# A change to a kernel

A Trainium2 kernel in Tile for eight cores. Each change is traced through the code before it is run; then its result is given, and at the end why.

## The inputs

From the reference program:

~~~python
kernel_name = 'mk_cond_seq_d1_seqx_r2_4a9d24'
~~~

The reference program's inputs, by name, type and shape, before any split over the cores:

~~~text
x: bfloat16 [2, 2048, 512]
cond_1024: bfloat16 [2, 512]
L0_cond_w_scale: bfloat16 [512, 512]
L0_cond_w_offset: bfloat16 [512, 512]
L0_cond_wq: bfloat16 [512, 512]
L0_cond_wk: bfloat16 [512, 512]
L0_cond_wv: bfloat16 [512, 512]
L0_cond_wo: bfloat16 [512, 512]
L0_cond_mlp_ln_scale: bfloat16 [512]
L0_cond_w1: bfloat16 [512, 2048]
L0_cond_w2: bfloat16 [2048, 512]
~~~

## The kernel

This version passes the check below. Parts that the changes do not touch are left out, as marked.

~~~python
import numpy as np
from concourse import mybir
import concourse.bass as bass
AF = mybir.ActivationFunctionType
OP = mybir.AluOpType
AX = mybir.AxisListType
f32 = mybir.dt.float32
bf16 = mybir.dt.bfloat16
f16 = mybir.dt.float16
L, D, NH, KD, MLP = 2048, 512, 16, 32, 2048
NT = L // 128
NCH = 4
SC = float(1.0 / np.sqrt(512.0))
SHIFT = 70.0
# ... lines 15 to 21 stand in the diff
def _rope_tables():
    inv = (10000.0 ** (-np.arange(0, KD, 2, dtype=np.float32) / KD)).astype(np.float32)
    ang = np.arange(L, dtype=np.float32)[:, None] * inv[None, :]
    c, s = np.cos(ang), np.sin(ang)
    cos = np.tile(np.repeat(c, 2, axis=1).T, (4, 1))
    sin = np.tile(np.stack([-s, s], axis=2).reshape(L, KD).T, (4, 1))
    tab = np.stack([cos, sin], axis=1).astype(np.float16)
    return np.ascontiguousarray(tab.reshape(128, 2, NCH, 512).transpose(2, 0, 1, 3))
def _exact_path(tc, ins, out, rope_dram, ident_dram, mask_dram):
    nc = tc.nc
    x, cond = ins["x"], ins["cond_1024"]
    wv3 = lambda nm: ins[nm][:, :].rearrange("(k p) c -> p k c", p=128)
    with (
        tc.sbuf_pool(name="xc", bufs=1) as cp,
        tc.sbuf_pool(name="xw", bufs=2) as wp,
        tc.psum_pool(name="xp", bufs=1) as pp,
    ):
        ident = cp.tile([128, 128], f16, name="xident")
        nc.sync.dma_start(ident[:], ident_dram[:, :])
        identb = cp.tile([128, 128], bf16, name="xidentb")
        nc.vector.tensor_copy(identb[:], ident[:])
        mask = cp.tile([128, 4], f32, name="xmask")
        nc.sync.dma_start(mask[:], mask_dram[:, :])
        nhalf = cp.tile([128, 1], f32, name="xnhalf")
        nc.vector.memset(nhalf[:], -0.5)
        lnw = cp.tile([128, 4], bf16, name="xlnw")
        nc.sync.dma_start(lnw[:], ins["L0_cond_mlp_ln_scale"][:].rearrange("(k p) -> p k", p=128))
        hT = cp.tile([128, 4, L], f16, name="xhT")
        qk = [cp.tile([128, 4, L], f16, name=f"xqk{m}") for m in range(2)]
        Vx = cp.tile([128, NT, 512], bf16, name="xV")
        qm = cp.tile([128, L], f16, name="xqm")
        yall = hT[:].rearrange("p k l -> p (k l)").rearrange("p (t c) -> p t c", c=512)
        def stats(xin):
            st = wp.tile([128, 6], f32, name="xst", tag="xst")
            nc.vector.bn_stats(st[:], xin)
            mv = wp.tile([128, 2], f32, name="xmv", tag="xmv")
            nc.vector.bn_aggr(mv[:], st[:])
            ve = wp.tile([128, 1], f32, name="xve", tag="xve")
            nc.vector.tensor_scalar(ve[:], mv[:, 1:2], EPS, None, OP.add)
            rs = wp.tile([128, 1], f32, name="xrs", tag="xrs")
            nc.gpsimd.tensor_tensor(rs[:], ve[:], nhalf[:], OP.pow)
            return mv, rs
        def transposed(src, idt, dt, dst):
            tp = pp.tile([128, 4, 128], dt, name="xtp", tag="xb", bufs=2)
            for k in range(4):
                nc.tensor.transpose(tp[:, k, :], src[:, 128 * k:128 * k + 128], idt[:])
            nc.vector.tensor_copy(dst, tp[:])
        with tc.For_i(0, 2) as bb:
            xb = x[bass.ds(bb, 1), :, :].rearrange("o l d -> (o l) d")
            condT = wp.tile([128, 4], bf16, name="xcond", tag="xcond")
            nc.sync.dma_start(condT[:], cond[bass.ds(bb, 1), :].rearrange("o (k p) -> p (o k)", p=128))
            mods = []
            for nm in ("L0_cond_w_scale", "L0_cond_w_offset"):
                w = wp.tile([128, 4, 512], bf16, name="xwm", tag="xwm")
                nc.sync.dma_start(w[:], wv3(nm))
                ps = pp.tile([128, 512], f32, name="xps", tag="xa", bufs=2)
                cb_ = wp.tile([128, 4, 128], bf16, name="xcb", tag="xcb")
                nc.vector.tensor_copy(cb_[:], condT[:].unsqueeze(2).to_broadcast([128, 4, 128]))
                for k in range(4):
                    nc.tensor.matmul(ps[:], cb_[:, k, :], w[:, k, :], start=(k == 0), stop=(k == 3))
                md = wp.tile([128, 512], f32, name="xmd", tag=f"xmd{len(mods)}", bufs=1)
                nc.vector.tensor_copy(md[:], ps[:])
                mods.append(md)
            with tc.For_i(0, NT) as t:
                xt = wp.tile([128, 512], bf16, name="xxt", tag="xxt")
                nc.sync.dma_start(xt[:], xb[bass.ds(t * 128, 128), :])
                mv, rs = stats(xt[:])
                h = wp.tile([128, 512], f32, name="xh", tag="xh")
                nc.vector.tensor_scalar(h[:], xt[:], mv[:, 0:1], rs[:], OP.subtract, OP.mult)
                nc.vector.tensor_tensor(h[:], h[:], mods[0][:], OP.mult)
                h16 = wp.tile([128, 512], f16, name="xh16", tag="xh16")
                nc.vector.tensor_tensor(h16[:], h[:], mods[1][:], OP.add)
                transposed(h16, ident, f16, hT[:, :, bass.ds(t * 128, 128)])
            for m, nm in enumerate(("L0_cond_wq", "L0_cond_wk")):
                w = wp.tile([128, 4, 512], bf16, name="xwm", tag="xwm")
                nc.sync.dma_start(w[:], wv3(nm))
                wB = wp.tile([128, 4, 512], bf16, name="xwB", tag="xwB", bufs=1)
                for hh in range(2):
                    nc.vector.tensor_copy(wB[:].rearrange("p k (i h) -> p k i h", h=2)[:, :, :, hh],
                                          w[:].rearrange("p k (i h) -> p k i h", h=2)[:, :, :, 1 - hh])
                with tc.For_i(0, NCH) as j:
                    rp = wp.tile([128, 2, 512], f16, name="xrp", tag="xrp")
                    nc.sync.dma_start(rp[:], rope_dram[bass.ds(j, 1), :, :, :].rearrange("o p a f -> (o p) a f"))
                    for cb in range(4):
                        ts = []
                        for i, ww in enumerate((w, wB)):
                            ps = pp.tile([128, 512], f32, name="xps", tag="xa", bufs=2)
# ... lines 109 to 112 left out
                            ts.append(tt)
                        nc.vector.tensor_tensor(qk[m][:, cb, bass.ds(j * 512, 512)], ts[0][:], ts[1][:], OP.add)
            w = wp.tile([128, 4, 512], bf16, name="xwm", tag="xwm")
            nc.sync.dma_start(w[:], wv3("L0_cond_wv"))
            with tc.For_i(0, NT) as t:
                ps = pp.tile([128, 512], f32, name="xps", tag="xa", bufs=2)
# ... lines 119 to 121 left out
            with tc.For_i(0, 4) as cb:
                with tc.For_i(0, 4) as hh:
# ... lines 124 to 126 left out
                    with tc.For_i(0, NT) as qt:
                        S = pp.tile([128, L], f32, name="xS", tag="xS", bufs=1)
                        for j in range(4):
                            nc.tensor.matmul(S[:, 512 * j:512 * j + 512], qm[:, bass.ds(qt * 128, 128)],
                                             qk[1][:, bass.ds(cb, 1), 512 * j:512 * j + 512].rearrange("p o l -> p (o l)"), start=True, stop=True)
                        mx = wp.tile([128, 1], f32, name="xmx", tag="xmx")
                        nc.vector.reduce_max(mx[:], S[:], axis=AX.X)
                        nm_ = wp.tile([128, 1], f32, name="xnm", tag="xnm")
                        nc.vector.tensor_scalar(nm_[:], mx[:], -SC, None, OP.mult)
                        P = wp.tile([128, L], bf16, name="xP", tag="xP")
                        sm = wp.tile([128, 1], f32, name="xsm", tag="xsm")
                        nc.scalar.activation(P[:], S[:], AF.Exp, bias=nm_[:], scale=SC, accum_out=sm[:])
                        PT = wp.tile([128, 16, 128], bf16, name="xPT", tag="xPT")
                        for q4 in range(4):
                            transposed(P[:, 512 * q4:512 * q4 + 512], identb, bf16, PT[:, 4 * q4:4 * q4 + 4, :])
                        yp = pp.tile([128, 512], f32, name="xps", tag="xa", bufs=2)
                        for kt in range(NT):
                            nc.tensor.matmul(yp[:, 0:32], PT[:, kt, :], Vx[:, kt, bass.ds(cb * 128 + hh * 32, 32)], start=(kt == 0), stop=(kt == NT - 1))
                        rc = wp.tile([128, 1], f32, name="xrc", tag="xrc")
                        nc.vector.reciprocal(rc[:], sm[:])
                        nc.vector.tensor_scalar(yall[:, bass.ds(qt, 1), bass.ds(cb * 128 + hh * 32, 32)].rearrange("p o c -> p (o c)"),
# ... lines 148 to 154 left out
            with tc.For_i(0, NT) as t:
# ... lines 156 to 159 left out
                ps = pp.tile([128, 512], f32, name="xps", tag="xa", bufs=2)
# ... lines 161 to 163 left out
                nc.vector.tensor_tensor(x1[:], ps[:], xt[:], OP.add)
# ... lines 165 to 170 left out
                H = pp.tile([128, L], f32, name="xS", tag="xS", bufs=1)
# ... lines 172 to 176 left out
                ps = pp.tile([128, 512], f32, name="xps", tag="xa", bufs=2)
# ... lines 178 to 180 left out
                nc.vector.tensor_tensor(ot[:], ps[:], x1[:], OP.add)
# ... lines 182 to 198 left out
def _fast_path(tc, ins, out, rope_dram, ident_dram, pid, b, g, bad):
    nc = tc.nc
    x, cond = ins["x"], ins["cond_1024"]
    with (
        tc.sbuf_pool(name="const", bufs=1) as cp,
        tc.sbuf_pool(name="work", bufs=2) as wp,
        tc.psum_pool(name="psum", bufs=1) as pp,
    ):
# ... lines 207 to 212 left out
        WA = cp.tile([128, 4, 2, 128], f16, name="WA")
        WB = cp.tile([128, 4, 2, 128], f16, name="WB")
# ... lines 215 to 218 left out
        xT = [xT0[:, :, 0, :, :], xT1[:, :, 0, :, :], xT23[:, :, 0, :, :], xT23[:, :, 1, :, :]]
        rope = [cp.tile([128, 2, 512], f16, name=f"rope{j}") for j in range(4)]
        qT = [cp.tile([128, 2, 512], f16, name=f"qT{j}") for j in range(4)]
        kT = [cp.tile([128, 2, 512], f16, name=f"kT{j}") for j in range(4)]
        V = [cp.tile([128, 4, 4, 33], bf16, name=f"V{j}") for j in range(4)]
# ... lines 224 to 230 left out
        nhalf = cp.tile([128, 4], f32, name="nhalf")
        sane = cp.tile([128, 8], f32, name="sane")
        ones = cp.tile([128, 1], f16, name="ones")
        mpad = [cp.tile([128, 2, 4, 128], f16, name=f"mpad{j}") for j in range(2)]
        mx = cp.tile([128, NCH, 2, 4, 2], f32, name="mx")
        xo = x[:, :, :].rearrange("b (c r t) d -> b c (r t) d", c=NCH, r=8)
        wr = lambda nm: ins[nm][:, bass.ds(g * 128, 128)].rearrange("(k p) c -> p k c", p=128)
        state = {}
        def open_exchange(dst):
            cm = tc.collective(replica_groups=GROUPS, shared_outs=[dst], sems=1)
            state["cm"] = (cm, cm.__enter__(), dst)
        def run_exchange(out_ap, in_ap, between=None, **kw):
            cm, cc, dst = state.pop("cm")
            inc = cc.remote_dma_broadcast_einops(out_ap, in_ap, remote_sem=cc.sems[0], **kw)
            if between is not None:
                between()
            cc.wait_inc(cc.sems[0], inc, acquire=[dst])
            cm.__exit__(None, None, None)
        ET = mybir.EngineType
        order = tc.manual_schedule(engines={ET.PE, ET.Activation, ET.DVE, ET.Pool, ET.SP})
        order.__enter__()
        open_exchange(xT0[:])
        nc.sync.dma_start(xres0[0:64, :], xo[0, 0, bass.ds(pid * 64, 64), :])
        nc.scalar.dma_start(xres0[64:128, :], xo[1, 0, bass.ds(pid * 64, 64), :])
        nc.sync.dma_start(wraw[:, :, 1, :], wr("L0_cond_wk"))
        nc.scalar.dma_start(condT[:], cond[bass.ds(b, 1), :].rearrange("o (k p) -> p (o k)", p=128))
        nc.scalar.dma_start(ident[:], ident_dram[:, :])
        nc.sync.dma_start(wraw[:, :, 0, :], wr("L0_cond_wq"))
        for bb in range(2):
            nc.sync.dma_start(xres13[64 * bb:64 * bb + 64, :, :], xo[bb, 1:4, bass.ds(pid * 64, 64), :].rearrange("c t d -> t c d"))
        nc.sync.dma_start(wsc[:], ins["L0_cond_w_scale"][:, :].rearrange("(k p) c -> p k c", p=128))
        nc.sync.dma_start(wof[:], ins["L0_cond_w_offset"][:, :].rearrange("(k p) c -> p k c", p=128))
        def loads_late():
            nc.sync.dma_start(rope[0][:], rope_dram[0])
            nc.sync.dma_start(wraw[:, :, 2, :], wr("L0_cond_wv"))
            for j in range(1, 4):
                nc.sync.dma_start(rope[j][:], rope_dram[j])
        w2v = ins["L0_cond_w2"][:, :].rearrange("(k p) c -> p k c", p=128)
        def load_wo():
            nc.sync.dma_start(lnw[:], ins["L0_cond_mlp_ln_scale"][:].rearrange("(k p) -> p k", p=128))
            nc.sync.dma_start(wo[:], ins["L0_cond_wo"][:, :].rearrange("(k p) c -> p k c", p=128))
        def load_w1(k):
            nc.sync.dma_start(w1[:, k, :], ins["L0_cond_w1"][128 * k:128 * k + 128, :])
        def load_w2(k):
            nc.sync.dma_start(w2[:, 4 * k:4 * k + 4, :], w2v[:, 4 * k:4 * k + 4, :])
        nc.gpsimd.memset(nhalf[:], -0.5)
        nc.gpsimd.memset(sane[:], 1.0)
        nc.gpsimd.memset(ones[:], 1.0)
        for j in range(1, 4):
            nc.gpsimd.memset(kT[j][:], 1.0)
        warm = wp.tile([128, 128], f16, name="warm", tag="warm", bufs=1)
        nc.vector.memset(warm[:].bitcast(f32), 0.0)
        nc.vector.memset(kT[0][:], 1.0)
        for j in range(4):
            nc.vector.memset(qT[j][:].bitcast(f32), 0.0)
        def swap_pairs(m):
            for h in range(2):
                nc.gpsimd.tensor_copy(wpB[:, :, m, :].rearrange("p k (i h) -> p k i h", h=2)[:, :, :, h],
                                      wraw[:, :, m, :].rearrange("p k (i h) -> p k i h", h=2)[:, :, :, 1 - h])
        def consts_late():
            for j in range(4):
                nc.gpsimd.memset(V[j][:, :, :, 32:33], VS)
            for jj in range(2):
                nc.gpsimd.memset(mpad[jj][:].bitcast(f32), 0.0)
        def ln_stats(xin):
            st = wp.tile([128, 6], f32, name="st", tag="st", bufs=4)
            nc.vector.bn_stats(st[:], xin)
            mv = wp.tile([128, 2], f32, name="mv", tag="mv", bufs=4)
            nc.vector.bn_aggr(mv[:], st[:])
            ve = wp.tile([128, 1], f32, name="ve", tag="ve", bufs=4)
            nc.vector.tensor_scalar(ve[:], mv[:, 1:2], EPS, None, OP.add)
            rs = wp.tile([128, 1], f32, name="rs", tag="rs", bufs=4)
            nc.gpsimd.tensor_tensor(rs[:], ve[:], nhalf[:, 0:1], OP.pow)
            return mv, rs
        def ln_apply(xin, h2, mv, rs):
            nc.vector.tensor_scalar(h2, xin, mv[:, 0:1], rs[:], OP.subtract, OP.mult)
        def share_norm(c, mvrs):
            xh = wp.tile([128, 512], f16, name="xh", tag="xh", bufs=4)
            ln_apply(xres[c], xh[:], *mvrs)
            return xh
# ... lines 311 to 317 stand in the diff
        def share_run(dst, send, between=None):
            run_exchange(dst[:].rearrange("p r c k t -> p r (c k t)"), send[:].rearrange("p b d c k t -> p (b d) (c k t)"),
                         between, rearrange="R p S f -> S p R f")
        def proj_mm(m, j, w, dst):
# ... lines 322 to 329 stand in the diff
        def pad_add(eng, dst, t1, t2, p):
            for jj in range(2):
                h = 2 * p + jj
                eng.tensor_tensor(dst[64 * jj:64 * jj + 32, p, :], t1[32 * h:32 * h + 32, :], t2[32 * h:32 * h + 32, :], OP.add)
        def pad_dma(eng, dst, t1, t2):
            r = wp.tile([128, 512], f16, name="rr", tag="rr", bufs=3)
# ... lines 336 to 342 stand in the diff
        def vproj_part(vp, j, ts):
            for t in ts:
                for k in range(4):
# ... lines 346 to 352 stand in the diff
        dummy(40)
        mrs = [ln_stats(xres[0])]
        swap_pairs(1)
        swap_pairs(0)
        xh = [share_norm(0, mrs[0])]
        snd = send_tile(1)
        share_fill(snd, 0, xh[0], 0, nc.scalar.copy)
        share_fill(snd, 0, xh[0], 1, nc.vector.tensor_copy)
        def mark():
            nc.gpsimd.memset(rope[0][0:1, 0, 0:1], 0.0)
        share_run(xT0, snd, mark)
# ... lines 364 to 370 stand in the diff
                                 condT[:, kc:kc + 1], start=(kc == 0), stop=(kc == 3))
        for j in range(1, 4):
            mrs.append(ln_stats(xres[j]))
        scl = cp.tile([128, 4], f32, name="scl")
        nc.vector.tensor_copy(scl[:], modp[:, 0:4])
        for k in range(4):
            nc.vector.tensor_scalar(WA[:, k, :, :], wraw[:, k, 0:2, :], scl[:, k:k + 1], None, OP.mult)
# ... lines 378 to 384 stand in the diff
                                 condT[:, kc:kc + 1], start=(kc == 0), stop=(kc == 3))
        dummy(8)
        ofs = cp.tile([128, 4], f16, name="ofs")
# ... lines 388 to 394 stand in the diff
        cc_ = cp.tile([128, 4], f32, name="cc")
        nc.vector.tensor_copy(cc_[:], cps[:, 0:4])
        def rope_evac(m, A, B):
            a = wp.tile([128, 512], f16, name="ra", tag="ra", bufs=2)
            b_ = wp.tile([128, 512], f16, name="rb", tag="rb", bufs=2)
            nc.scalar.activation(a[:], A, AF.Identity, bias=cc_[:, m:m + 1])
            nc.scalar.activation(b_[:], B, AF.Identity, bias=cc_[:, 2 + m:3 + m])
            return a, b_
        snd = send_tile(1)
        share_fill(snd, 0, xh[1], 0, nc.scalar.copy)
        share_fill(snd, 0, xh[1], 1, nc.vector.tensor_copy)
        share_run(xT1, snd)
        open_exchange(xT23[:])
        dummy(8)
# ... lines 409 to 415 stand in the diff
        for i, m in enumerate((1, 0)):
            S = Ss[i]
            ra, rb = rope_evac(m, S[:, 0, :], S[:, 1, :])
            t1, t2 = rtiles()
            nc.vector.tensor_tensor(t1[:], ra[:], rope[0][:, 0, :], OP.mult)
            nc.vector.tensor_tensor(t2[:], rb[:], rope[0][:, 1, :], OP.mult)
            kq.append((t1, t2))
            pad_add(nc.vector, (qT, kT)[m][0], t1, t2, 0)
# ... lines 424 to 481 stand in the diff
            t1, t2 = rtiles()
            nc.gpsimd.tensor_tensor(t1[:], ra[:], rope[j][:, 0, :], OP.mult)
            nc.gpsimd.tensor_tensor(t2[:], rb[:], rope[j][:, 1, :], OP.mult)
# ... lines 485 to 497 stand in the diff
            if h == 0:
                return
            qa = wp.tile([128, 512], f16, name="qa", tag="qa", bufs=2)
            qb = wp.tile([128, 512], f16, name="qb", tag="qb", bufs=2)
            nc.vector.tensor_scalar(qa[:], A[:], cc_[:, m:m + 1], None, OP.add)
            for h in range(2):
                nc.sync.dma_start(qb[:].rearrange("(i h) f -> h i f", h=2)[h], qa[:].rearrange("(i h) f -> h i f", h=2)[1 - h])
            state["qk"[m], c] = (qa, qb)
        def q_rope(c):
            qa, qb = state["q", c]
            t1, t2 = rtiles()
            nc.vector.tensor_tensor(t1[:], qa[:], rope[c][:, 0, :], OP.mult)
            nc.vector.tensor_tensor(t2[:], qb[:], rope[c][:, 1, :], OP.mult)
            pad_dma(nc.vector, qT[c], t1, t2)
        def k_rope(j):
            qa, qb = state["k", j]
            t1, t2 = rtiles()
            nc.vector.tensor_tensor(t1[:], qa[:], rope[j][:, 0, :], OP.mult)
            nc.vector.tensor_tensor(t2[:], qb[:], rope[j][:, 1, :], OP.mult)
            pad_add(nc.vector, kT[j], t1, t2, 0)
            pad_add(nc.gpsimd, kT[j], t1, t2, 1)
        steps = [(c, p, kt) for c in range(NCH) for p in range(2) for kt in range(NT)]
        hooks = [[] for _ in range(len(steps) + 1)]
        def at(i, fn, *a):
            hooks[i].append((fn, a))
        def pv(i):
# ... lines 524 to 537 stand in the diff
            if p == 0:
# ... lines 539 to 546 stand in the diff
                                    a0[:, :, 0:32].rearrange("p (a b) c -> p a b c", b=2),
                                    rc[:].rearrange("p (a b) -> p a b", b=2).unsqueeze(3).to_broadcast([128, 4, 2, 32]), OP.mult)
            nc.vector.scalar_tensor_tensor(sane[:], a0[:, :, 32], LO, sane[:], OP.is_ge, OP.mult)
# ... lines 550 to 556 stand in the diff
                ys = wp.tile([128, 8, 64], f16, name="ys", tag="ys", bufs=2)
            else:
                ys = wp.tile([128, 8, 72], f16, name="ysl", tag="ysl", bufs=1)
                nc.vector.tensor_copy(ys[:, :, 64:72], sane[:].unsqueeze(1).to_broadcast([128, 8, 8]))
            nc.vector.tensor_scalar(ys[:, :, 0:64], ty[:].rearrange("p a (h b) -> p (a h) b", b=64), cv[:], None, OP.add)
            run_exchange(state["recv", c][:], ys[:], rearrange="R p S f -> S p R f")
            if c < NCH - 1:
                state["every", c] = wp.tile([128, 8, 512], bf16, name="every", tag="every", bufs=2)
                open_exchange(state["every", c][:])
            else:
                state["every", c] = wp.tile([128, 2, 8, 256], bf16, name="every", tag="every", bufs=2)
                open_exchange(state["every", c][:, 0, :, :])
# ... lines 569 to 575 stand in the diff
                    nc.tensor.matmul(xp[64 * bb:64 * bb + 64, :], recv[:, 4 * bb + gg, 0:64], wo[:, gg, :], start=(gg == 0), stop=(gg == 3))
            if 3 not in gs:
                return
            x1 = wp.tile([128, 512], f32, name="x1", tag="x1", bufs=2)
            nc.vector.tensor_tensor(x1[:], xp[:], xres[c], OP.add)
            state["x1", c] = x1
            state["ln", c] = ln_stats(x1[:])
        def m_ln(c):
            h2 = wp.tile([128, 512], f16, name="h2", tag="h2", bufs=2)
            ln_apply(state["x1", c][:], h2[:], *state["ln", c])
# ... lines 586 to 592 stand in the diff
            nc.vector.tensor_tensor(hT[:], th[:], lnw[:].unsqueeze(2).to_broadcast([128, 4, 128]), OP.mult)
            state["hT", c] = hT
            state["G", c] = wp.tile([128, 16, 128], f16, name="G", tag="G", bufs=2)
# ... lines 596 to 602 stand in the diff
                for k in range(4):
                    nc.tensor.matmul(hp[:, 128 * mm:128 * mm + 128], w1[:, k, 128 * m:128 * m + 128], hT[:, k, :],
                                     start=(k == 0), stop=(k == 3))
            if 3 not in ms:
                return
# ... lines 608 to 614 stand in the diff
            nc.gpsimd.tensor_scalar(sq[:], sq[:], 0.044715, 1.0, OP.mult, OP.add)
            nc.gpsimd.tensor_tensor(sq[:], sq[:], hb[:], OP.mult)
            state["hb", c, m4] = (hb, sq)
        def m_gelu(c, m4):
            hb, sq = state["hb", c, m4]
            nc.scalar.activation(sq[:], sq[:], AF.Tanh, scale=float(np.sqrt(2.0 / np.pi)))
# ... lines 621 to 627 stand in the diff
        def m_out(c):
            ot = wp.tile([128, 512], bf16, name="ot", tag="ot", bufs=2)
            nc.vector.scalar_tensor_tensor(ot[:], state["op", c][:], 0.5, state["x1", c][:], OP.mult, OP.add)
            every = state["every", c]
            run_exchange(every[:], ot[:], repeat="R p f -> S p R f")
            if c + 1 < NCH - 1:
                state["recv", c + 1] = wp.tile([128, 8, 64], f16, name="recv", tag="recv", bufs=2)
            else:
                state["recv", c + 1] = wp.tile([128, 8, 72], f16, name="recvl", tag="recvl", bufs=1)
            open_exchange(state["recv", c + 1][:])
        def m_store(c):
            every = state["every", c]
            for bb in range(2):
                nc.sync.dma_start(out[bb, 512 * c:512 * c + 512, :].rearrange("(r t) d -> t r d", r=8), every[64 * bb:64 * bb + 64, :, :])
        def check_rows(recv):
            low = wp.tile([128, 1], f32, name="low", tag="low", bufs=1)
# ... lines 644 to 656 stand in the diff
                nc.vector.tensor_tensor(ot[:], op[:], state["x1", c][:, cs], OP.add)
                every = state["every", c][:, half, :, :]
                run_exchange(every, ot[:], repeat="R p f -> S p R f")
                if half == 0:
                    open_exchange(state["every", c][:, 1, :, :])
                for bb in range(2):
# ... lines 663 to 683 stand in the diff
        def pad1():
            pad_add(nc.vector, kT[0], *kq[0], 1)
            pad_add(nc.vector, qT[0], *kq[1], 1)
            pad_add(nc.gpsimd, kT[1], *k1t, 1)
        cv = cp.tile([128, 1], f32, name="cv")
        order.__exit__(None, None, None)
        order = tc.manual_schedule(engines={ET.PE, ET.Activation, ET.DVE, ET.SP})
        order.__enter__()
        A01, A23 = (0, 1), (2, 3)
        at(0, k_part, 2, 0, A01)
        at(1, k_part, 2, 0, A23)
        at(1, pad1)
        at(2, k_part, 2, 1, A01)
# ... lines 697 to 746 stand in the diff
            if j >= 0 and (j % NT or j == 0):
                if j % NT == 1 and j > NT:
                    pv(j - 1)
                pv(j)
            for fn, a in hooks[i]:
# ... lines 752 to 758 stand in the diff
        c = NCH - 1
        m_store(c - 1)
        warm_pe(7)
        exchange(c)
        warm_pe(14)
        m_wo(c)
        warm_pe(14)
        m_ln(c)
        m_tr(c)
        warm_pe(5)
        for m4 in range(4):
            m_w1(c, m4, (0, 1, 2, 3), last=True)
        check_rows(state["recv", c])
        m_last(c)
        order.__exit__(None, None, None)
~~~

## The check

Each version is built for the chip and then run in the instruction-level simulator with its race detector on. The run must end, and the outputs must be finite and agree with the reference within bounds. A version can fail by a data race, a semaphore race, a deadlock, NaN or inf, wrong values, a read of memory that it has not written, or a refusal by the build. The simulator fills memory that was never written with NaN and refuses most reads of bytes that still belong to an earlier tile. Tile gives a tile its slot at its first write; tiles of one tag take their slots in the order in which the code first writes them, while other ready work may be reordered; a deadlock over slots is found when the kernel is built.

## Change 1, to the kernel above

~~~diff
--- before.py
+++ after.py
@@ -15,7 +15,7 @@
 VS = 2.0 ** -10
 EPS = 1e-5
 GROUPS = [list(range(8))]
-LAG = 2
+LAG = 3
 LO, HI = 2.0 ** -112, 1e34
 def input_shard_spec():
     return {}
@@ -311,7 +311,7 @@
         def send_tile(n):
             return wp.tile([128, 2, 4, n, 4, 64], f16, name="send", tag=f"send{n}", bufs=3 - n)
         def share_fill(send, i, xh, bb, cpy):
-            tp = pp.tile([128, 4, 64], f16, name="tp", tag="m", bufs=2)
+            tp = pp.tile([128, 4, 64], f16, name="tp", tag="S", bufs=3)
             for k in range(4):
                 nc.tensor.transpose(tp[:, k, :], xh[64 * bb:64 * bb + 64, 128 * k:128 * k + 128], ident[64 * bb:64 * bb + 64, 64 * bb:64 * bb + 64])
             cpy(send[:, bb, :, i, :, :], tp[:].unsqueeze(1).to_broadcast([128, 4, 4, 64]))
@@ -322,8 +322,8 @@
             for k in range(4):
                 nc.tensor.matmul(dst, w[:, k, m, :], xT[j][:, :, k, :], start=(k == 0), stop=(k == 3))
         def rtiles():
-            t1 = wp.tile([128, 512], f16, name="t1", tag="t1", bufs=4)
-            t2 = wp.tile([128, 512], f16, name="t2", tag="t2", bufs=4)
+            t1 = wp.tile([128, 512], f16, name="t1", tag="t1", bufs=3)
+            t2 = wp.tile([128, 512], f16, name="t2", tag="t2", bufs=3)
             return t1, t2
         def rope_half(m, j, h, src, dst):
             nc.vector.scalar_tensor_tensor(dst[:], src, cc_[:, 2 * h + m:2 * h + m + 1], rope[j][:, h, :], OP.add, OP.mult)
@@ -336,7 +336,7 @@
             eng.tensor_tensor(r[:], t1[:], t2[:], OP.add)
             for h in range(4):
                 nc.sync.dma_start(dst[64 * (h % 2):64 * (h % 2) + 32, h // 2, :], r[32 * h:32 * h + 32, :])
-        def vproj_mm(j, tag="m", bufs=2):
+        def vproj_mm(j, tag="m", bufs=1):
             vp = pp.tile([128, 4, 4, 32], f32, name="vp", tag=tag, bufs=bufs)
             vproj_part(vp, j, range(4))
             return vp
@@ -346,7 +346,7 @@
                     for hh in range(2):
                         nc.tensor.matmul(vp[64 * hh:64 * hh + 64, t, :, :].rearrange("p a b -> p (a b)"), xT[j][:, 2 * t + hh, k, :], WV[:, k, :],
                                          start=(k == 0), stop=(k == 3))
-        wps = pp.tile([128, 128], f32, name="wps", tag="acc1", bufs=1)
+        wps = pp.tile([128, 128], f32, name="wps", tag="m", bufs=1)
         def dummy(n):
             for i in range(n):
                 nc.tensor.matmul(wps[:], warm[:], warm[:], start=True, stop=True)
@@ -364,7 +364,7 @@
         open_exchange(xT1[:])
         loads_late()
         dummy(38)
-        modp = pp.tile([128, 8], f32, name="modp", tag="acc0", bufs=1)
+        modp = pp.tile([128, 8], f32, name="modp", tag="acc", bufs=1)
         for dc in range(4):
             for kc in range(4):
                 nc.tensor.matmul(modp[:, dc:dc + 1], wsc[:, kc, dc * 128:dc * 128 + 128],
@@ -378,7 +378,7 @@
         for k in range(4):
             nc.scalar.activation(WB[:, k, :, :], wpB[:, k, :, :], AF.Copy, scale=scl[:, k:k + 1])
         dummy(14)
-        modo = pp.tile([128, 8], f32, name="modo", tag="acc0", bufs=1)
+        modo = pp.tile([128, 8], f32, name="modo", tag="acc", bufs=1)
         for dc in range(4):
             for kc in range(4):
                 nc.tensor.matmul(modo[:, dc:dc + 1], wof[:, kc, dc * 128:dc * 128 + 128],
@@ -388,7 +388,7 @@
         nc.vector.tensor_copy(ofs[:], modo[:, 0:4])
         for j in range(1, 4):
             xh.append(share_norm(j, mrs[j]))
-        cps = pp.tile([128, 8], f32, name="cps", tag="acc0", bufs=1)
+        cps = pp.tile([128, 8], f32, name="cps", tag="acc", bufs=1)
         for m in range(4):
             for k in range(4):
                 nc.tensor.matmul(cps[:, m:m + 1], (wraw, wpB)[m // 2][:, k, m % 2, :], ofs[:, k:k + 1], start=(k == 0), stop=(k == 3))
@@ -409,7 +409,7 @@
         kq = []
         Ss = []
         for m in (1, 0):
-            S = pp.tile([128, 2, 512], f32, name="S", tag="S", bufs=2)
+            S = pp.tile([128, 2, 512], f32, name="S", tag="S", bufs=3)
             proj_mm(m, 0, WA, S[:, 0, :])
             proj_mm(m, 0, WB, S[:, 1, :])
             Ss.append(S)
@@ -424,58 +424,50 @@
         consts_late()
         for k in range(4):
             nc.gpsimd.tensor_scalar(WV[:, k, :], wraw[:, k, 2, :], scl[:, k:k + 1], None, OP.mult)
-        def submax(c, p, t, tag):
+        def submax(c, p, t):
             qs = slice(128 * t, 128 * t + 128)
-            if tag == "S":
-                S = pp.tile([128, 2, 512], f32, name="S", tag="S", bufs=2)
-                Ss = [S[:, 0, :], S[:, 1, :]]
-            else:
-                Ss = [pp.tile([128, 512], f32, name="Sm", tag="m", bufs=2)[:] for _ in range(2)]
+            S = pp.tile([128, 2, 512], f32, name="S", tag="S", bufs=3)
             for h in range(2):
-                nc.tensor.matmul(Ss[h], qT[c][64 * h:64 * h + 64, p, qs], kT[0][64 * h:64 * h + 64, p, :], start=True, stop=True)
-            if tag == "S":
-                nc.vector.reduce_max(mx[:, c, p, t, :], S[:], axis=AX.X)
-            else:
-                for h in range(2):
-                    nc.vector.reduce_max(mx[:, c, p, t, h:h + 1], Ss[h], axis=AX.X)
+                nc.tensor.matmul(S[:, h, :], qT[c][64 * h:64 * h + 64, p, qs], kT[0][64 * h:64 * h + 64, p, :], start=True, stop=True)
+            nc.vector.reduce_max(mx[:, c, p, t, :], S[:], axis=AX.X)
         def max_col(c, p):
             nc.vector.tensor_scalar(mpad[c % 2][:, p, :, 32::64], mx[:, c, p, :, :], -1.0, -SHIFT / SC, OP.mult, OP.add)
         def max_add(c, p):
-            tq = pp.tile([128, 4, 128], f16, name="tq", tag="m", bufs=2)
+            tq = pp.tile([128, 4, 128], f16, name="tq", tag="m", bufs=1)
             for t in range(4):
                 nc.tensor.transpose(tq[:, t, :], mpad[c % 2][:, p, t, :], ident[:])
             nc.vector.tensor_tensor(qT[c][:, p, :], qT[c][:, p, :], tq[:].rearrange("p a b -> p (a b)"), OP.add)
-        submax(0, 0, 0, "S")
-        submax(0, 0, 1, "S")
+        submax(0, 0, 0)
+        submax(0, 0, 1)
         snd = send_tile(2)
         share_fill(snd, 0, xh[2], 0, nc.scalar.copy)
         share_fill(snd, 0, xh[2], 1, nc.scalar.copy)
-        A1 = pp.tile([128, 512], f32, name="A1", tag="acc0", bufs=1)
-        B1 = pp.tile([128, 512], f32, name="B1", tag="acc1", bufs=1)
-        proj_mm(1, 1, WA, A1[:])
-        submax(0, 0, 2, "S")
+        AB1 = pp.tile([128, 2, 512], f32, name="AB1", tag="S", bufs=3)
+        A1, B1 = AB1[:, 0, :], AB1[:, 1, :]
+        proj_mm(1, 1, WA, A1)
+        submax(0, 0, 2)
         share_fill(snd, 1, xh[3], 0, nc.scalar.copy)
         share_fill(snd, 1, xh[3], 1, nc.scalar.copy)
         share_run(xT23, snd)
         recv0 = wp.tile([128, 8, 64], f16, name="recv", tag="recv", bufs=2)
         state["recv", 0] = recv0
         open_exchange(recv0[:])
-        proj_mm(1, 1, WB, B1[:])
-        ra, rb = rope_evac(1, A1[:], B1[:])
-        submax(0, 0, 3, "S")
+        proj_mm(1, 1, WB, B1)
+        ra, rb = rope_evac(1, A1, B1)
+        submax(0, 0, 3)
         k1t = rtiles()
         nc.gpsimd.tensor_tensor(k1t[0][:], ra[:], rope[1][:, 0, :], OP.mult)
         nc.gpsimd.tensor_tensor(k1t[1][:], rb[:], rope[1][:, 1, :], OP.mult)
         vp = vproj_mm(0)
         nc.scalar.activation(V[0][:, :, :, 0:32], vp[:], AF.Copy, scale=VS)
-        vp1 = vproj_mm(1, "acc0", 1)
+        vp1 = vproj_mm(1, "acc", 1)
         max_col(0, 0)
         max_add(0, 0)
         nc.vector.tensor_scalar(V[1][:, :, :, 0:32], vp1[:], VS, None, OP.mult)
         pad_add(nc.vector, kT[1], *k1t, 0)
         def k_mm(j):
-            A = pp.tile([128, 512], f32, name="A", tag="m", bufs=2)
-            B = pp.tile([128, 512], f32, name="B", tag="m", bufs=2)
+            A = pp.tile([128, 512], f32, name="A", tag="m", bufs=1)
+            B = pp.tile([128, 512], f32, name="B", tag="m", bufs=1)
             proj_mm(1, j, WA, A[:])
             proj_mm(1, j, WB, B[:])
             ra, rb = rope_evac(1, A[:], B[:])
@@ -485,13 +477,13 @@
             pad_dma(nc.gpsimd, kT[j], t1, t2)
         def v_part(j, ts):
             if 0 in ts:
-                state["vp", j] = pp.tile([128, 4, 4, 32], f32, name="vp", tag="m", bufs=2)
+                state["vp", j] = pp.tile([128, 4, 4, 32], f32, name="vp", tag="m", bufs=1)
             vproj_part(state["vp", j], j, ts)
             if 3 in ts:
                 nc.vector.tensor_scalar(V[j][:, :, :, 0:32], state["vp", j][:], VS, None, OP.mult)
         def q_half(c, h, m=0):
             if h == 0:
-                state["qA", c] = pp.tile([128, 512], f32, name="A", tag="m", bufs=2)
+                state["qA", c] = pp.tile([128, 512], f32, name="A", tag="m", bufs=1)
             A = state["qA", c]
             for k in (2 * h, 2 * h + 1):
                 nc.tensor.matmul(A[:], WA[:, k, m, :], xT[c][:, :, k, :], start=(k == 0), stop=(k == 3))
@@ -524,14 +516,12 @@
             c, p, kt = steps[i]
             P = state.pop(("P", i))
             if kt == 0:
-                state["acc"] = [pp.tile([128, 4, 2, 33], f32, name=f"acc{r}", tag=f"acc{r}", bufs=1) for r in range(2)]
+                state["acc"] = pp.tile([128, 4, 2, 33], f32, name="acc", tag="acc", bufs=1)
             acc = state["acc"]
             for qt in range(4):
                 for h in range(2):
-                    for r in range(2):
-                        nc.tensor.matmul(acc[r][:, qt, h, :], P[64 * r:64 * r + 64, h, 128 * qt:128 * qt + 128],
-                                         V[kt // 4][64 * r:64 * r + 64, kt % 4, 2 * p + h, :],
-                                         start=(kt == 0 and qt == 0 and h == 0), stop=(kt == NT - 1), skip_group_check=True)
+                    nc.tensor.matmul(acc[:, qt, h, :], P[:, h, 128 * qt:128 * qt + 128], V[kt // 4][:, kt % 4, 2 * p + h, :],
+                                     start=(kt == 0 and qt == 0 and h == 0), stop=(kt == NT - 1), skip_group_check=True)
             if kt == NT - 1:
                 finish_pair(c, p, acc)
         def finish_pair(c, p, acc):
@@ -539,8 +529,7 @@
                 state["yb"] = wp.tile([128, 4, 128], f16, name="yb", tag="yb", bufs=2)
             yb = state["yb"]
             a0 = wp.tile([128, 8, 33], f32, name="a0", tag="a0", bufs=2)
-            nc.vector.tensor_copy(a0[:], acc[0][:].rearrange("p a b c -> p (a b) c"))
-            nc.vector.tensor_tensor(a0[:], a0[:], acc[1][:].rearrange("p a b c -> p (a b) c"), OP.add)
+            nc.vector.tensor_copy(a0[:], acc[:].rearrange("p a b c -> p (a b) c"))
             rc = wp.tile([128, 8], f32, name="rc", tag="rc", bufs=2)
             nc.vector.reciprocal(rc[:], a0[:, :, 32])
             nc.vector.tensor_tensor(yb[:, :, 64 * p:64 * p + 64].rearrange("p a (b c) -> p a b c", c=32),
@@ -550,7 +539,7 @@
             nc.vector.scalar_tensor_tensor(sane[:], a0[:, :, 32], HI, sane[:], OP.is_le, OP.mult)
         def exchange(c):
             yb = state["yb"]
-            ty = pp.tile([128, 4, 128], f16, name="ty", tag="m", bufs=2)
+            ty = pp.tile([128, 4, 128], f16, name="ty", tag="m", bufs=1)
             for qt in range(4):
                 nc.tensor.transpose(ty[:, qt, :], yb[:, qt, :], ident[:])
             if c < NCH - 1:
@@ -569,7 +558,7 @@
         def m_wo(c, gs=range(4)):
             recv = state["recv", c]
             if 0 in gs:
-                state["xp", c] = pp.tile([128, 512], f32, name="xp", tag="m", bufs=2)
+                state["xp", c] = pp.tile([128, 512], f32, name="xp", tag="m", bufs=1)
             xp = state["xp", c]
             for gg in gs:
                 for bb in range(2):
@@ -586,7 +575,7 @@
             state["h2", c] = h2
         def m_tr(c):
             h2 = state["h2", c]
-            th = pp.tile([128, 4, 128], f16, name="th", tag="m", bufs=2)
+            th = pp.tile([128, 4, 128], f16, name="th", tag="m", bufs=1)
             for k in range(4):
                 nc.tensor.transpose(th[:, k, :], h2[:, 128 * k:128 * k + 128], ident[:])
             hT = wp.tile([128, 4, 128], f16, name="hT", tag="hT", bufs=2)
@@ -596,7 +585,7 @@
         def m_w1(c, m4, ms, last=False):
             hT = state["hT", c]
             if 0 in ms:
-                state["hp", c, m4] = pp.tile([128, 512], f32, name="hp", tag="m", bufs=2)
+                state["hp", c, m4] = pp.tile([128, 512], f32, name="hp", tag="m", bufs=1)
             hp = state["hp", c, m4]
             for mm in ms:
                 m = 4 * m4 + mm
@@ -608,7 +597,7 @@
             if last:
                 nc.scalar.activation(state["G", c][:, 4 * m4:4 * m4 + 4, :].rearrange("p a b -> p (a b)"), hp[:], AF.Gelu_apprx_tanh)
                 return
-            hb = wp.tile([128, 512], f16, name="hb", tag="hb", bufs=4)
+            hb = wp.tile([128, 512], f16, name="hb", tag="hb", bufs=3)
             nc.vector.tensor_copy(hb[:], hp[:])
             sq = wp.tile([128, 512], f16, name="sq", tag="sq", bufs=3)
             nc.gpsimd.tensor_tensor(sq[:], hb[:], hb[:], OP.mult)
@@ -621,7 +610,7 @@
             nc.vector.scalar_tensor_tensor(state["G", c][:, 4 * m4:4 * m4 + 4, :].rearrange("p a b -> p (a b)"), sq[:], 1.0, hb[:], OP.add, OP.mult)
         def m_w2(c, m8):
             if m8 == 0:
-                state["op", c] = pp.tile([128, 512], f32, name="op", tag="m", bufs=2)
+                state["op", c] = pp.tile([128, 512], f32, name="op", tag="m", bufs=1)
             op = state["op", c]
             for m in range(2 * m8, 2 * m8 + 2):
                 nc.tensor.matmul(op[:], state["G", c][:, m, :], w2[:, m, :], start=(m == 0), stop=(m == 15))
@@ -644,13 +633,13 @@
             nc.vector.tensor_reduce(low[:], recv[:, :, 64:72], AX.XY, OP.min)
             off = wp.tile([128, 1], f16, name="off", tag="off", bufs=1)
             nc.vector.tensor_scalar(off[:], low[:], -1.0, 1.0, OP.mult, OP.add)
-            fps = pp.tile([1, 8], f32, name="fps", tag="S", bufs=2)
+            fps = pp.tile([1, 8], f32, name="fps", tag="S", bufs=3)
             nc.tensor.matmul(fps[:, 0:1], off[:], ones[:], start=True, stop=True)
             nc.vector.tensor_copy(bad[:], fps[:, 0:1])
         def m_last(c):
             for half in range(2):
                 cs = slice(256 * half, 256 * half + 256)
-                op = pp.tile([128, 256], f32, name="oph", tag="m", bufs=2)
+                op = pp.tile([128, 256], f32, name="oph", tag="m", bufs=1)
                 for m in range(16):
                     nc.tensor.matmul(op[:], state["G", c][:, m, :], w2[:, m, cs], start=(m == 0), stop=(m == 15))
                 ot = wp.tile([128, 256], bf16, name="oth", tag="oth", bufs=2)
@@ -663,21 +652,21 @@
                     (nc.sync, nc.scalar)[bb].dma_start(out[bb, 512 * c:512 * c + 512, cs].rearrange("(r t) d -> t r d", r=8), every[64 * bb:64 * bb + 64, :, :])
         def k_part(j, h, ks):
             if 0 in ks:
-                state["kA", j] = pp.tile([128, 512], f32, name="A", tag="m", bufs=2)
-            A = state["kA", j]
+                state["kA", j] = pp.tile([128, 2, 512], f32, name="S", tag="S", bufs=3) if h == 0 else state["kA", j]
+            A = state["kA", j][:, h, :]
             for k in ks:
-                nc.tensor.matmul(A[:], (WA, WB)[h][:, k, 1, :], xT[j][:, :, k, :], start=(k == 0), stop=(k == 3))
+                nc.tensor.matmul(A, (WA, WB)[h][:, k, 1, :], xT[j][:, :, k, :], start=(k == 0), stop=(k == 3))
             if 3 not in ks:
                 return
             if h == 0:
                 state["k", j] = rtiles()
             t = state["k", j][h]
-            rope_half(1, j, h, A[:], t)
+            rope_half(1, j, h, A, t)
             if h == 1:
                 pad_add(nc.vector, kT[j], *state["k", j], 0)
                 pad_add(nc.gpsimd, kT[j], *state["k", j], 1)
         def vbias():
-            cvp = pp.tile([128, 8], f32, name="cvp", tag="m", bufs=2)
+            cvp = pp.tile([128, 8], f32, name="cvp", tag="m", bufs=1)
             for k in range(4):
                 nc.tensor.matmul(cvp[:, 0:1], wraw[:, k, 2, :], ofs[:, k:k + 1], start=(k == 0), stop=(k == 3))
             nc.vector.tensor_copy(cv[:], cvp[:, 0:1])
@@ -697,50 +686,59 @@
         at(3, k_part, 2, 1, A23)
         at(4, q_half, 3, 0, 1)
         at(5, q_half, 3, 1, 1)
-        at(6, v_part, 2, A01)
-        at(7, v_part, 2, A23)
+        at(7, v_part, 2, A01)
+        at(8, v_part, 2, A23)
         at(9, k_rope, 3)
-        at(12, v_part, 3, A01)
-        at(13, v_part, 3, A23)
+        at(11, v_part, 3, A01)
+        at(12, v_part, 3, A23)
         at(17, vbias)
         at(20, load_wo)
         for k in range(4):
             at(22 + 2 * k, load_w1, k)
             at(36 + 3 * k, load_w2, k)
-        subs = [((0, 1), (8, 9, 10, 11), 11, 14), ((1, 0), (23, 24, 25, 26), 26, 28), ((1, 1), (28, 29, 30, 31), 31, 37),
-                ((2, 0), (44, 47, 50, 53), 53, 56), ((2, 1), (69, 70, 73, 74), 74, 76), ((3, 0), (79, 82, 85, 88), 88, 89),
-                ((3, 1), (98, 100, 101, 102), 102, 105)]
+        subs = [((0, 1), (6, 9, 10, 13), 13, 14), ((1, 0), (23, 24, 25, 26), 26, 28), ((1, 1), (28, 29, 30, 31), 31, 38)]
+        for c in (2, 3):
+            o = 32 * c - 32
+            subs += [((c, 0), (o + 12, o + 13, o + 16, o + 19), o + 19, o + 25), ((c, 1), (o + 22, o + 35, o + 37, o + 38), o + 38, o + 43)]
+        for c in range(1, NCH):
+            o = 32 * c
+            if c < NCH - 1:
+                at(o + 2, q_half, c + 1, 0)
+                at(o + 3, q_half, c + 1, 1)
+                at(o + 7, q_rope, c + 1)
+        at(15, q_half, 1, 0)
+        at(16, q_half, 1, 1)
+        at(19, q_rope, 1)
         for (c, p), ts, tc_, ta in subs:
             for t in range(4):
-                at(ts[t], submax, c, p, t, "m")
+                at(ts[t], submax, c, p, t)
             at(tc_, max_col, c, p)
             at(ta, max_add, c, p)
-        for c, o, r in ((1, 15, 19), (2, 36, 41), (3, 67, 72)):
-            at(o, q_half, c, 0)
-            at(o + 1, q_half, c, 1)
-            at(r, q_rope, c)
         for c in range(1, NCH):
             o = 32 * c
-            at(o + 3, exchange, c - 1)
-            at(o + 7, m_wo, c - 1, (0, 1))
-            at(o + 8, m_wo, c - 1, (2, 3))
-            at(o + 10, m_ln, c - 1)
-            at(o + 11, m_tr, c - 1)
+            at(o + 4, exchange, c - 1)
+            at(o + 8, m_wo, c - 1, (0, 1))
+            at(o + 9, m_wo, c - 1, (2, 3))
+            at(o + 11, m_ln, c - 1)
+            at(o + 13, m_tr, c - 1)
             for m4 in range(4):
-                at(o + 13 + 3 * m4, m_w1, c - 1, m4, (0, 1))
-                at(o + 14 + 3 * m4, m_w1, c - 1, m4, (2, 3))
-                at(o + 19 + 3 * m4, m_gelu, c - 1, m4)
+                at(o + 14 + 3 * m4, m_w1, c - 1, m4, (0, 1))
+                at(o + 15 + 3 * m4, m_w1, c - 1, m4, (2, 3))
+                at(o + 20 + 3 * m4, m_gelu, c - 1, m4)
+        for c in range(1, NCH):
+            o = 32 * c
+            last = c == NCH - 1
             for m8 in range(8):
-                at(o + (25, 26, 27, 28, 29, 30, 31, 31)[m8], m_w2, c - 1, m8)
-            at(o + 31, m_out, c - 1)
-            if c < NCH - 1:
-                at(o + 37, m_store, c - 1)
+                at(o + ((26, 27, 28, 29, 30, 31, 32, 33), (26, 27, 28, 28, 29, 30, 31, 31))[last][m8], m_w2, c - 1, m8)
+            at(o + (33, 31)[last], m_out, c - 1)
+            if not last:
+                at(o + 39, m_store, c - 1)
         for i, (c, p, kt) in enumerate(steps):
-            S = pp.tile([128, 2, 512], f32, name="S", tag="S", bufs=2)
+            S = pp.tile([128, 2, 512], f32, name="S", tag="S", bufs=3)
             for h in range(2):
                 nc.tensor.matmul(S[:, h, :], kT[kt // 4][64 * h:64 * h + 64, p, 128 * (kt % 4):128 * (kt % 4) + 128],
                                  qT[c][64 * h:64 * h + 64, p, :], start=True, stop=True)
-            P = wp.tile([128, 2, 512], bf16, name="P", tag="P", bufs=4)
+            P = wp.tile([128, 2, 512], bf16, name="P", tag="P", bufs=5)
             nc.scalar.activation(P[:], S[:], AF.Exp, scale=SC)
             state["P", i] = P
             j = i - LAG
@@ -752,7 +750,7 @@
                 fn(*a)
         for i in range(len(steps) - LAG, len(steps)):
             pv(i)
-        wtail = pp.tile([128, 512], f32, name="wtail", tag="S", bufs=2)
+        wtail = pp.tile([128, 512], f32, name="wtail", tag="S", bufs=3)
         def warm_pe(n):
             for i in range(n):
                 nc.tensor.matmul(wtail[:], warm[:], w2[:, 0, :], start=True, stop=True)
~~~

### Trace

1. Hunks in order.
 - `LAG` goes from 2 to 3.
 - `share_fill`'s `tp` moves from tag m to tag S, bufs 3.
 - `t1`/`t2` drop from 4 bufs to 3.
 - `vproj_mm` and every other m tile drop to bufs=1; `wps` moves from acc1 to m.
 - `modp`, `modo`, `cps`, `vp1` and the PV accumulator share tag acc, bufs=1.
 - S goes to bufs=3; `submax` always uses S.
 - `A1`/`B1` become halves of the S tile `AB1`.
 - `pv` contracts 128 rows into one `acc`; `finish_pair` loses its add.
 - `hb` drops 4 to 3; `P` rises 4 to 5.
 - `k_part` keeps both halves in one S tile.
 - The hook numbers are rewritten.

2. Space. S is [128, 2, 512] f32, 4 KiB or two banks; three make six. One m bank and one acc bank bring it to 8 of 8. `acc` holds 4·2·33·4 = 1056 bytes, inside one bank. In SBUF, `P` adds 2 KiB, `t1`/`t2` give back 2 KiB and `hb` 1 KiB, so the pool shrinks by 1 KiB.

3. `P` with LAG 3. First trips: `pv(0)` runs at i=3, with P0..P3 live. Middle: j=16 at i=19 is skipped by `j % NT or j == 0`; at i=20 P16..P20 are live, five tiles in five slots, then `pv(16)` and `pv(17)` run. Last: i=127 runs `pv(124)`, and the tail loop from 125 does 125, 126, 127. Every P is consumed once.

4. The accumulator. `start=(kt == 0 and qt == 0 and h == 0)` clears the bits of the bank on all four quadrants, since 128 output partitions are written. The other seven first writes find clear bits and overwrite; later ones add. The Trainium skill's PSUM page states just this behaviour for one `first_mm` with disjoint columns. Operands `P[:, h, ...]` and `V[...][:, kt % 4, ...]` both start at partition 0, with K=128, so the two former 64-row sums become one. Slot: `finish_pair` for step 15 is traced in `pv(15)` at i=18, before `pv(16)` writes the next `acc`. Before step 0, `vp1` is read into `V[1]`, and `modp`, `modo` and `cps` are each copied out before the next is written.

5. Can one m slot deadlock? A tile must finish before the next is first written. Prelude: `wps` is last written by the printed `dummy(8)` before the first `S` loop; then come `vproj_mm(0)` and its copy, then `tq`. Hook holds in order:
 - 4–5 q_half(3, m=1); 7–8 and 11–12 v_part; 14 max_add; 15–16 q_half; 17 vbias; 28 max_add.
 - 34–35 q_half(2); 36 exchange; 38 max_add; 40–41 m_wo; 45 m_tr; 46–47, 49–50, 52–53, 55–56 m_w1; 57 max_add; 58–65 m_w2, with `m_out` reading `op` at 65.
 - 66–67 q_half(3); 68 exchange; 72–73; 75; 77; 78–79, 81–82, 84–85, 87–88; 89 max_add; 90–97.
 - 100; 104–105; 107; 109; 110–111, 113–114, 116–117, 119–120; 122–127.
 No two overlap. The tail is sequential, and each `oph` is read before the next.

6. `k_mm` writes `A` and `B` in tag m before reading either. No printed `at` or call names it: j=2 goes by `k_part`, j=3 by `q_half(3, ·, 1)` and `k_rope`. It is dead code.

7. S with a long-lived tile. `kA` is held from hook 0 to hook 3 while the S tiles of steps 1, 2 and 3 pass. Slots come from a free pool, so two remain and each is released by its Exp. `AB1` is held across `submax(0, 0, 2)` and two `tp` tiles in the same way. The two early `Ss` tiles leave a third slot. `wtail` and `fps` need at most two of three. Each half of S is its own bank, so DVE reading `kA` half 0 while PE fills half 1 does not share a bank.

8. `t1` with 3 slots. Live after the prelude: `kq[0]`, `kq[1]`, `k1t`, exactly three. Hook 1 runs `k_part(2, 0, A23)` before `pad1`, since it is registered first, and its `rope_half` writes a fourth `t1` on DVE. Does that wait for ever? `kq`'s last readers are DVE adds in `pad1`, behind `rope_half` in the fixed DVE order, so those slots cannot come first. `k1t`'s last reader is `pad_add(nc.gpsimd, kT[1], *k1t, 1)`, and the second `manual_schedule` lists PE, Activation, DVE and SP, without Pool. That Pool add needs only `k1t`, already written, and `kT[1]`; it is ready and may go ahead, and the DVE reader of `k1t` at p=0 precedes. The slot is freed and `rope_half` proceeds. The fourth `t2` is first written at hook 3, after `pad1`. Later pairs (hooks 9, 19, 39, 71) are consumed in place. This rests on Pool being free to move ahead, and is the thinnest margin.

9. `hb`: written at 47, 50, 53, 56 and freed by `m_gelu` at 52, 55, 58, 61; two live at most, and the same holds for `sq`.

10. Producers before consumers.
 - `kT[2]` is complete at hook 3, needed at step 8; `kT[3]` at 9, step 12.
 - `V[2]` at hook 8, `pv(8)` at i=11; `V[3]` at 12, `pv(12)` at i=15.
 - `max_add` at 14, 28, 38, 57, 75, 89, 107 serves steps 16, 32, 48, 64, 80, 96, 112. Each `submax` set ends no later than its `max_col`, registered first. `q_rope` at 19, 39, 71 precedes `submax` at 23, 44, 76.
 - `yb` for c=0 ends in `pv(31)` at i=34, exchange at 36; for c=1 at 66, exchange 68; for c=2 at 98, exchange 100.
 - `G`: in the last chunk `m_gelu` m4=3 is at 125 and m8=6 at 127; in the others 61 against 64.

11. Exchanges alternate: 36, 65, 68, 97, 100, 127, then the tail, so each `open_exchange` is met by its own run. `every` for c=2 is opened at 100 after the store of c=0 at 71. Waits inside the collective are untouched.

12. Weighing: nothing is certain to fail. The riskiest new access is the fourth `t1` at hook 1, closed by `pad_add(nc.gpsimd, kT[1], *k1t, 1)`, which is on Pool and so not behind `rope_half` in the DVE order. Were that wrong, the failure would be a deadlock at build. The forecast is a pass.

Verdict before the run: it passes the check (chance of passing: 82 in 100).

### Result

The version passed the check.

## Why change 1 passed

A near version deadlocked:

~~~text
concourse.bass_interp.DeadlockException: Deadlock detected!
Tile tq_1340 (needed by I-1341, InstMatmult from kernel.py::438) is waiting for a slot of tag 'm' of pool 'psum' (bufs=1); all of that tag's slots are held by A_1324.
If the tiles on a line above must be live at the same time, raise bufs= for their tag or give some of them another tag.
Core 0, ins I-1342, InstMatmult from kernel.py::438 deadlocked waiting for instruction I-1341, InstMatmult from kernel.py::438 to start in instruction I-1342
Core 0, ins I-1343, InstMatmult from kernel.py::438 deadlocked waiting for instruction I-1342, InstMatmult from kernel.py::438 to start in instruction I-1343
[cut]
~~~

From that version to this one:

~~~diff
--- before.py
+++ after.py
@@ -697,7 +697,17 @@
             at(22 + 2 * k, load_w1, k)
             at(36 + 3 * k, load_w2, k)
-        subs = [((0, 1), (6, 9, 10, 13), 13, 14), ((1, 0), (23, 24, 25, 26), 26, 28), ((1, 1), (28, 29, 30, 31), 31, 37),
-                ((2, 0), (44, 47, 50, 53), 53, 56), ((2, 1), (69, 70, 73, 74), 74, 76), ((3, 0), (79, 82, 85, 88), 88, 89),
-                ((3, 1), (98, 100, 101, 102), 102, 105)]
+        subs = [((0, 1), (6, 9, 10, 13), 13, 14), ((1, 0), (23, 24, 25, 26), 26, 28), ((1, 1), (28, 29, 30, 31), 31, 38)]
+        for c in (2, 3):
+            o = 32 * c - 32
+            subs += [((c, 0), (o + 12, o + 13, o + 16, o + 19), o + 19, o + 25), ((c, 1), (o + 22, o + 35, o + 37, o + 38), o + 38, o + 43)]
+        for c in range(1, NCH):
+            o = 32 * c
+            if c < NCH - 1:
+                at(o + 2, q_half, c + 1, 0)
+                at(o + 3, q_half, c + 1, 1)
+                at(o + 7, q_rope, c + 1)
+        at(15, q_half, 1, 0)
+        at(16, q_half, 1, 1)
+        at(19, q_rope, 1)
         for (c, p), ts, tc_, ta in subs:
             for t in range(4):
@@ -705,24 +715,23 @@
             at(tc_, max_col, c, p)
             at(ta, max_add, c, p)
-        for c, o, r in ((1, 15, 19), (2, 36, 41), (3, 67, 72)):
-            at(o, q_half, c, 0)
-            at(o + 1, q_half, c, 1)
-            at(r, q_rope, c)
         for c in range(1, NCH):
             o = 32 * c
-            at(o + 3, exchange, c - 1)
-            at(o + 7, m_wo, c - 1, (0, 1))
-            at(o + 8, m_wo, c - 1, (2, 3))
-            at(o + 10, m_ln, c - 1)
-            at(o + 11, m_tr, c - 1)
+            at(o + 4, exchange, c - 1)
+            at(o + 8, m_wo, c - 1, (0, 1))
+            at(o + 9, m_wo, c - 1, (2, 3))
+            at(o + 11, m_ln, c - 1)
+            at(o + 13, m_tr, c - 1)
             for m4 in range(4):
-                at(o + 13 + 3 * m4, m_w1, c - 1, m4, (0, 1))
-                at(o + 14 + 3 * m4, m_w1, c - 1, m4, (2, 3))
-                at(o + 19 + 3 * m4, m_gelu, c - 1, m4)
+                at(o + 14 + 3 * m4, m_w1, c - 1, m4, (0, 1))
+                at(o + 15 + 3 * m4, m_w1, c - 1, m4, (2, 3))
+                at(o + 20 + 3 * m4, m_gelu, c - 1, m4)
+        for c in range(1, NCH):
+            o = 32 * c
+            last = c == NCH - 1
             for m8 in range(8):
-                at(o + (25, 26, 27, 28, 29, 30, 31, 31)[m8], m_w2, c - 1, m8)
-            at(o + 31, m_out, c - 1)
-            if c < NCH - 1:
-                at(o + 37, m_store, c - 1)
+                at(o + ((26, 27, 28, 29, 30, 31, 32, 33), (26, 27, 28, 28, 29, 30, 31, 31))[last][m8], m_w2, c - 1, m8)
+            at(o + (33, 31)[last], m_out, c - 1)
+            if not last:
+                at(o + 39, m_store, c - 1)
         for i, (c, p, kt) in enumerate(steps):
             S = pp.tile([128, 2, 512], f32, name="S", tag="S", bufs=3)
~~~

It holds because no two tiles of tag `m` are live at once, although `bufs=1` leaves that tag a single slot. One place where it can break is `q_half`. Its tile `A` is first written by the `h == 0` call and is not read until `qa` is computed after the `h == 1` call, so nothing else of tag `m` may be written between the two hooks.

In the near version, `(2, 36, 41)` put the halves of `q_half` for chunk 2 at hooks 36 and 37. The entry `((1, 1), (28, 29, 30, 31), 31, 37)` put `max_add` at hook 37 as well, and it was registered first. Its transposes into `tq` therefore precede the second half on PE, whose order is fixed. `tq` needs the slot of `A`, while `A` can only be released after matmuls queued behind `tq`. The message says exactly this: `tq` waits, the slot is "held by A_1324". That hook 37 is the place is likely; no other `max_add` of that version falls between two halves.

`at(o + 2, q_half, c + 1, 0)` and `at(o + 3, q_half, c + 1, 1)` move the halves to 34 and 35, and `max_add` goes to 38. They also clear a second clash, not run: the old `exchange` at 67 fell between halves at 67 and 68.

On a chip. No chip run of this version is shown, and a pass in the simulator leaves that open.

The trace in hindsight. The forecast was right. Step 5 decided it: its hook list shows 34–35 `q_half`, 36 `exchange`, 38 `max_add`, then 66–67 and 68, and the recount agrees, 58–65 and 122–127 included. Step 12 ranks the fourth `t1` as riskiest, while the near version's run shows the single `m` slot to be at least as thin; step 5 had already closed it. Step 8 leaned on Pool being free to run ahead; the build's success settles that no slot deadlock arises there. Step 6 rests on no printed call of `k_mm`, and the pass agrees.

To carry over. When a PSUM tag is cut to one buffer under a fixed engine order, list for each tile the hooks from first write to last read, and check that no other tile of that tag is written in between, counting registration order within one hook.
